# A change to a kernel

A Trainium2 kernel in Tile for eight cores. Each change is traced through the code before it is run; then its result is given, and at the end why.

## The inputs

From the reference program:

~~~python
kernel_name = 'mk_pixart_resid_d1_seqx_r2_48d257'
~~~

The reference program's inputs, by name, type and shape, before any split over the cores:

~~~text
x: bfloat16 [8, 512, 512]
ctx_1024: bfloat16 [8, 512, 512]
cond_1024: bfloat16 [8, 512]
L0_xcond_fusion_W: bfloat16 [512, 1024]
L0_xcond_fusion_b: bfloat16 [512]
L0_xcond_ln_gamma: bfloat16 [512]
L0_xcond_ln_beta: bfloat16 [512]
L0_ffn_W_fc: bfloat16 [2048, 512]
L0_ffn_ln_w: bfloat16 [2048]
L0_ffn_ln_b: bfloat16 [2048]
L0_ffn_W_proj: bfloat16 [512, 2048]
~~~

## The kernel

This version passes the check below.

~~~python
import concourse.bass as bass
import concourse.tile as tile
from concourse import mybir
from concourse.masks import make_identity
from concourse.replica_groups import PhysicalAddress, get_dma_mask_from_physical, logical_to_physical_core_id
AF = mybir.ActivationFunctionType
ALU = mybir.AluOpType
BF = mybir.dt.bfloat16
F32 = mybir.dt.float32
ET = mybir.EngineType
MESH = ("core_a", "core_b", "hbm")
def input_shard_spec():
    return {
        "x": (MESH, None, None),
        "L0_xcond_fusion_W": (MESH, None),
        "L0_xcond_fusion_b": (MESH,),
        "L0_ffn_W_fc": (MESH, None),
        "L0_ffn_W_proj": (None, MESH),
        "L0_ffn_ln_w": (MESH,),
        "L0_ffn_ln_b": (MESH,),
    }
def kernel(tc, ins, outs):
    nc = tc.nc
    out = outs[0]
    x, ctx, cond = ins["x"], ins["ctx_1024"], ins["cond_1024"]
    gam, bet = ins["L0_xcond_ln_gamma"], ins["L0_xcond_ln_beta"]
    GROUPS = [list(range(8))]
    pid = nc.sync.partition_id()
    with tc.sbuf_pool(name="cst", bufs=1) as cst, \
            tc.sbuf_pool(name="sm", bufs=4) as sm, \
            tc.psum_pool(name="pu", bufs=1) as pu:
        wk_cm = tc.sbuf_pool(name="wka", bufs=2)
        wk = wk_cm.__enter__()
        def ps_bf(tag="prep", bufs=1):
            return pu.tile([128, 1024], BF, name=tag, bufs=bufs)
        def ps_f(tag="prep", bufs=1):
            return pu.tile([128, 512], F32, name=tag, bufs=bufs)
        def ps_u(d):
            return ps_f("u%d" % d, 2)
        x_sb = cst.tile([128, 4, 512], BF, name="x_sb")
        xv = x[0].rearrange("(t p) d -> p t d", p=128)
        nc.scalar.dma_start(out=x_sb[:, 0:2, :], in_=xv[:, 0:2, :])
        nc.sync.dma_start(out=x_sb[:, 2:4, :], in_=xv[:, 2:4, :])
        ctx0 = wk.tile([128, 4, 512], BF, name="big0", bufs=1)
        nc.scalar.dma_start(out=ctx0[:], in_=ctx[0].rearrange("(t p) i -> p t i", p=128))
        lA = pid // 4 + 1
        rowu = (pid % 4) * 128
        wall = cst.tile([128, 2, 512], BF, name="wall")
        gcol = cst.tile([128, 4], BF, name="gcol")
        bcol_ = cst.tile([128, 4], BF, name="bcol")
        c0row = cst.tile([128, 512], BF, name="c0row")
        gb2 = cst.tile([128, 512], BF, name="gb2")
        nc.gpsimd.memset(c0row[:], 0.0)
        nc.gpsimd.memset(gb2[:], 0.0)
        cbc = cst.tile([128, 3], BF, name="cbc")
        wfu = cst.tile([64, 2, 512], BF, name="wfu")
        fc_mine = cst.tile([128, 2, 512], BF, name="fc_mine")
        pr_mine = cst.tile([128, 4, 256], BF, name="pr_mine")
        lnw = cst.tile([128, 2], BF, name="lnw")
        lnb = cst.tile([128, 2], BF, name="lnb")
        def ld(o, i):
            nc.sync.dma_start(out=o, in_=i)
        ld(wall[:, 0, :], ctx[bass.ds(lA, 1), bass.ds(rowu, 128), :].rearrange("l p i -> p (l i)"))
        ld(gcol[:], gam.rearrange("(t p) -> p t", p=128))
        ld(c0row[0:1, :], cond[0:1, :])
        ld(fc_mine[:], ins["L0_ffn_W_fc"].rearrange("(t p) d -> p t d", p=128))
        ld(pr_mine[:], ins["L0_ffn_W_proj"].rearrange("(t p) h -> p t h", p=128))
        ld(wall[:, 1, :], ctx[3, bass.ds(rowu, 128), :])
        ld(wfu[:], ins["L0_xcond_fusion_W"].rearrange("p (l i) -> p l i", l=2))
        ld(bcol_[:], bet.rearrange("(t p) -> p t", p=128))
        ld(cbc[:, 0:1], cond[bass.ds(lA, 1), bass.ds(rowu, 128)].rearrange("l p -> p l"))
        ld(cbc[:, 1:2], cond[3:4, bass.ds(rowu, 128)].rearrange("l p -> p l"))
        ld(cbc[0:64, 2:3], ins["L0_xcond_fusion_b"].rearrange("(p o) -> p o", o=1))
        ld(gb2[0:1, :], gam.rearrange("(o h) -> o h", o=1))
        ld(gb2[1:2, :], bet.rearrange("(o h) -> o h", o=1))
        ld(lnw[:], ins["L0_ffn_ln_w"].rearrange("(t p) -> p t", p=128))
        ld(lnb[:], ins["L0_ffn_ln_b"].rearrange("(t p) -> p t", p=128))
        ident = cst.tile([128, 128], BF, name="ident")
        make_identity(nc, ident[:])
        identf = cst.tile([128, 128], F32, name="identf")
        ones = cst.tile([128, 512], BF, name="ones")
        nc.vector.memset(ones[:], 1.0)
        warm = sm.tile([128, 1], BF, name="warm", bufs=1)
        nc.scalar.activation(warm[:], ones[:, 0:1], AF.Sigmoid)
        wp = ps_f("res1")
        for _ in range(6):
            nc.tensor.matmul(wp[:], ones[:, 0:128], ones[:], start=True, stop=True)
        def keep_warm(n):
            for _ in range(n):
                nc.tensor.matmul(wp[:], ones[:, 0:128], ones[:], start=True, stop=True)
        def dummies(n):
            p = ps_f()
            for _ in range(n):
                nc.tensor.matmul(p[:], ones[:, 0:128], ones[:], start=True, stop=True)
        inv512 = cst.tile([128, 1], BF, name="inv512")
        nc.vector.memset(inv512[:], 1.0 / 512)
        inv2048 = cst.tile([128, 1], BF, name="inv2048")
        nc.vector.memset(inv2048[:], 1.0 / 2048)
        onesf = cst.tile([128, 128], F32, name="onesf")
        nc.gpsimd.memset(onesf[:], 1.0)
        mhalf = cst.tile([128, 8], F32, name="mhalf")
        nc.gpsimd.memset(mhalf[:], -0.5)
        dg = cst.tile([128, 4, 128], BF, name="dg")
        gf = cst.tile([128, 4], F32, name="gf")
        cT_m = cst.tile([128, 2, 4, 128], BF, name="cT_m")
        fu_m = cst.tile([128, 2, 4, 64], BF, name="fu_m")
        cTA = cst.tile([128, 8, 4, 128], BF, name="cTA")
        cTB = cst.tile([128, 8, 4, 128], BF, name="cTB")
        fusT = cst.tile([128, 8, 2, 4, 64], BF, name="fusT")
        brow0_m = cst.tile([2, 128], BF, name="brow0_m")
        brow0 = cst.tile([128, 8, 128], BF, name="brow0")
        brow_m = cst.tile([2, 192], BF, name="brow_m")
        brow = cst.tile([128, 8, 192], BF, name="brow")
        nc.gpsimd.memset(brow0[:], 0.0)
        nc.gpsimd.memset(brow[:], 0.0)
        nbt = {}
        for i in range(8):
            nbt[i] = cst.tile([128, 256], BF, name="nbt%d" % i)
        fcT_m = cst.tile([128, 4, 256], BF, name="fcT_m")
        fcT = cst.tile([128, 8, 4, 256], BF, name="fcT")
        prT_m = cst.tile([128, 2, 512], BF, name="prT_m")
        prT = cst.tile([128, 8, 2, 512], BF, name="prT")
        asum_m = cst.tile([128, 2], F32, name="asum_m")
        asum = cst.tile([128, 8, 2], F32, name="asum")
        cc_m = cst.tile([128, 4, 2], F32, name="cc_m")
        ccg = cst.tile([128, 8, 4, 2], F32, name="ccg")
        cc_cm = tc.collective(replica_groups=GROUPS, sems=9,
                              shared_outs=[cTA[:], cTB[:], fusT[:], brow0[0:2], brow[0:2], fcT[:], prT[:], asum[:], ccg[:]])
        cc = cc_cm.__enter__()
        if True:
            S = cc.sems
            def gather(dst, src, pat, sem):
                cc.remote_dma_broadcast_einops(dst, src, remote_sem=sem, repeat=pat)
                cc.wait_inc(sem, 16, acquire=[dst])
            def rstd_of(var, n):
                ve = sm.tile([128, 4], F32, name="ve")
                nc.vector.tensor_scalar(ve[:, 0:n], var, 1e-5, None, ALU.add)
                rs = sm.tile([128, 4], F32, name="rs")
                nc.gpsimd.tensor_tensor(rs[:, 0:n], ve[:, 0:n], mhalf[:, 0:n], ALU.pow)
                return rs
            order = tc.manual_schedule(engines={ET.DVE, ET.Activation, ET.PE, ET.Pool})
            order.__enter__()
            idn = cst.tile([128, 128], BF, name="idn")
            cb = cst.tile([128, 3, 2], BF, name="cb")
            bt2 = cst.tile([128, 4, 2], BF, name="bt2")
            ng = cst.tile([128, 4], BF, name="ng")
            wT = wk.tile([128, 3, 512], BF, name="wT", bufs=1)
            W0 = cst.tile([128, 4, 512], BF, name="W0")
            c12 = cst.tile([128, 2, 512], F32, name="c12")
            xb = cst.tile([128, 4, 512], BF, name="xb")
            wb = cst.tile([128, 2, 2], BF, name="wb")
            lnwf = cst.tile([128, 2], F32, name="lnwf")
            th = cst.tile([128, 2], F32, name="th")
            nth = cst.tile([128, 2], F32, name="nth")
            st6 = sm.tile([128, 4, 6], F32, name="bst")
            mv = sm.tile([128, 4, 2], F32, name="mv")
            xn = wk.tile([128, 4, 512], BF, name="big1", bufs=1)
            xT = {c: cst.tile([128, 4, 256], BF, name="xT%d" % c) for c in range(2)}
            def bn(t):
                nc.vector.bn_stats(st6[:, t, :], x_sb[:, t, :])
                nc.vector.bn_aggr(mv[:, t, :], st6[:, t, :])
            def xnorm(t, rs):
                nc.vector.tensor_scalar(xn[:, t, :], x_sb[:, t, :], mv[:, t, 0:1], rs[:, t % 2:t % 2 + 1], ALU.subtract, ALU.mult)
            def w0_T(kp):
                p = ps_bf(("prep", "res0")[kp])
                for i in range(2):
                    for t in range(4):
                        nc.tensor.transpose(p[:, i * 512 + t * 128:i * 512 + (t + 1) * 128],
                                            ctx0[:, t, (kp * 2 + i) * 128:(kp * 2 + i + 1) * 128], ident[:])
                return p
            def xT_T(c):
                p = ps_bf("u1", 2)
                for k in range(4):
                    for t in range(2):
                        o = k * 256 + t * 128
                        nc.tensor.transpose(p[:, o:o + 128], xn[:, 2 * c + t, k * 128:(k + 1) * 128], ident[:])
                return p
            def row_T(u):
                p = ps_bf(("res0", "res0", "prep")[u])
                if u < 2:
                    for k in range(4):
                        nc.tensor.transpose(p[:, k * 128:(k + 1) * 128], wall[:, u, k * 128:(k + 1) * 128], ident[:])
                else:
                    for i in range(2):
                        for k in range(4):
                            o = (i * 4 + k) * 64
                            nc.tensor.transpose(p[:, o:o + 64], wfu[:, i, k * 128:(k + 1) * 128], ident[0:64, 0:64])
                return p
            bn(0)
            bn(1)
            rs01 = rstd_of(mv[:, 0:2, 1], 2)
            bn(2)
            xnorm(0, rs01)
            xnorm(1, rs01)
            bn(3)
            rs23 = rstd_of(mv[:, 2:4, 1], 2)
            pA, pB = w0_T(0), w0_T(1)
            nc.scalar.copy(W0[:, 0:2, :], pA[:])
            nc.vector.tensor_copy(W0[:, 2:4, :], pB[:])
            nc.gpsimd.tensor_copy(gf[:], gcol[:])
            for h in range(4):
                nc.gpsimd.tensor_scalar(dg[:, h, :], ident[:], gf[:, h:h + 1], None, ALU.mult)
            nc.gpsimd.tensor_scalar(ng[:], gcol[:], -1.0 / 512, None, ALU.mult)
            p = xT_T(0)
            nc.vector.tensor_copy(xT[0][:, 0:2, :], p[:, 0:512])
            nc.scalar.copy(xT[0][:, 2:4, :], p[:, 512:1024])
            keep_warm(2)
            xnorm(2, rs23)
            xnorm(3, rs23)
            p = row_T(0)
            nc.scalar.copy(wT[:, 0, :], p[:, 0:512])
            nc.gpsimd.memset(cb[:], 0.0)
            nc.gpsimd.memset(bt2[:], 0.0)
            nc.gpsimd.tensor_copy(cb[:, 0:2, 0], cbc[:, 0:2])
            nc.gpsimd.tensor_copy(cb[0:64, 2, 0:1], cbc[0:64, 2:3])
            nc.gpsimd.tensor_copy(bt2[:, :, 1], bcol_[:])
            def unit(u, dst):
                q = ps_f(("res1", "res0", "res1")[u])
                n, parts = (128, 1) if u < 2 else (64, 2)
                for i in range(parts):
                    o = i * 256
                    for k in range(4):
                        rhs = wT[:, u, o + k * n:o + (k + 1) * n].rearrange("p (o f) -> p o f", o=1).to_broadcast([128, 4, n])
                        nc.tensor.matmul(q[:, o:o + 4 * n], ng[:, k:k + 1].to_broadcast([128, 128]), rhs, start=(k == 0), stop=False)
                    for k in range(4):
                        sl = slice(o + k * n, o + (k + 1) * n)
                        nc.tensor.matmul(q[:, sl], dg[:, k, :], wT[:, u, sl], start=False, stop=(k == 3))
                nc.scalar.copy(dst, q[:])
            def bias_mm(o, u):
                nc.tensor.matmul(o, cb[:, u, :], ident[:], start=True, stop=False)
                for k in range(4):
                    nc.tensor.matmul(o, bt2[:, k, :], wT[:, u, k * 128:(k + 1) * 128], start=False, stop=(k == 3))
            def bias_row0():
                p = ps_f()
                bias_mm(p[0:2, 0:128], 0)
                nc.scalar.copy(brow0_m[:], p[0:2, 0:128])
            def bias_rows():
                p = ps_f()
                bias_mm(p[0:2, 0:128], 1)
                nc.tensor.matmul(p[0:2, 128:192], cb[0:64, 2, :], ident[0:64, 0:64], start=True, stop=False)
                for i in range(8):
                    nc.tensor.matmul(p[0:2, 128:192], bt2[:, i % 4, :], wT[:, 2, i * 64:(i + 1) * 64], start=False, stop=(i == 7))
                nc.scalar.copy(brow_m[:], p[0:2, 0:192])
            def abs_sum(k):
                w = (fc_mine, pr_mine)[k]
                junk = wk.tile([128, 1024], BF, name="qpos", bufs=1)
                nc.scalar.activation(junk[:], w[:], AF.Abs, accum_out=asum_m[:, k:k + 1])
            def identities():
                nc.gpsimd.tensor_copy(identf[:], ident[:])
                nc.gpsimd.tensor_scalar(idn[:], ident[:], 0.5, None, ALU.mult)
            def thresholds():
                as2 = sm.tile([128, 2], F32, name="as2")
                nc.vector.tensor_reduce(as2[:], asum[:].rearrange("p r f -> p f r"), mybir.AxisListType.X, ALU.add)
                thp = ps_f()
                nc.tensor.matmul(thp[:, 0:2], onesf[:], as2[:], start=True, stop=True)
                nc.vector.tensor_scalar(th[:], thp[:, 0:2], 0.5 / (2048 * 512), 0.5e-6, ALU.mult, ALU.add)
                nc.vector.tensor_scalar(th[:], th[:], 1.0 + 2.0 ** -22, None, ALU.mult)
                nc.vector.tensor_scalar(nth[:], th[:], -1.0, None, ALU.mult)
            sg = {}
            def signs(w, i, j):
                if i == 0 and j == 0:
                    sg[w] = wk.tile([128, 2, 1024], BF, name="big%d" % w, bufs=1)
                src = (fc_mine, pr_mine)[w]
                sl = slice(j * 512, (j + 1) * 512)
                nc.scalar.activation(sg[w][:, i, sl], src[:].rearrange("p a b -> p (a b)")[:, sl], AF.Sign, bias=(nth, th)[i][:, w:w + 1])
            def sgn_T(p, po, w, o):
                for i in range(2):
                    nc.tensor.matmul(p[:, po:po + 128], sg[w][:, i, o:o + 128], idn[:], start=(i == 0), stop=(i == 1))
            fcp = {}
            def fc_T(kp):
                p = fcp[kp] = ps_f()
                for k in range(2):
                    for t in range(2):
                        sgn_T(p, k * 256 + t * 128, 0, t * 512 + (kp * 2 + k) * 128)
            def fc_C(kp):
                nc.scalar.copy(fcT_m[:, kp * 2:kp * 2 + 2, :], fcp[kp][:])
            def ln_cols():
                nc.vector.tensor_copy(wb[:, :, 0], lnw[:])
                nc.vector.tensor_copy(wb[:, :, 1], lnb[:])
                nc.vector.tensor_copy(lnwf[:], lnw[:])
            prQd = {}
            prp = {}
            def pr_T(j):
                p = prp[j] = ps_f()
                for t in range(4):
                    sgn_T(p, t * 128, 1, t * 256 + j * 128)
            def pr_C(j):
                if j == 0:
                    prQd[0] = wk.tile([128, 2, 512], BF, name="qpos", bufs=1)
                nc.scalar.copy(prQd[0][:, j, :], prp[j][:])
            def pr_M(j):
                nc.scalar.mul(prT_m[:, j, :], prQd[0][:, j, :], lnwf[:, j:j + 1])
            def cc_cols():
                ccp = ps_f()
                prQ = prQd[0]
                for dt in range(4):
                    for j in range(2):
                        nc.tensor.matmul(ccp[:, dt * 2:dt * 2 + 2], prQ[:, j, dt * 128:(dt + 1) * 128], wb[:, j, :], start=(j == 0), stop=(j == 1))
                nc.vector.tensor_copy(cc_m[:], ccp[:, 0:8])
            ccs = cst.tile([128, 8], F32, name="ccs")
            def c_row(q):
                bc = ps_f("res%d" % q)
                for dt in range(4):
                    nc.tensor.matmul(bc[:, dt * 128:(dt + 1) * 128], ccs[:, dt * 2 + q:dt * 2 + q + 1].to_broadcast([128, 128]), identf[:], start=True, stop=True)
                nc.scalar.copy(c12[:, q, :], bc[:])
            fbt = {}
            def f_bias():
                p = ps_f()
                nc.tensor.matmul(p[:], ones[:, 0:128], brow[:, :, 128:192], start=True, stop=True)
                fbt[0] = wk.tile([128, 1, 512], BF, name="fbt", bufs=1)
                nc.scalar.copy(fbt[0][:, 0, :], p[:])
            def x_bias(q):
                sl = slice(2 * q, 2 * q + 2)
                nc.vector.tensor_tensor(xb[:, sl, :], x_sb[:, sl, :], fbt[0][:].to_broadcast([128, 2, 512]), ALU.add)
            inp = {(d, c): xT[c] for d in range(2) for c in range(2)}
            nbp = {}
            rfin, rsfin = {}, {}
            for d in range(2):
                rsfin[d] = cst.tile([128, 4], F32, name="rsf%d" % d)
            stt = pu.tile([128, 2, 256], F32, name="st", bufs=1)
            def wcol(l, k, h):
                if l == 0:
                    return W0[:, k, h * 128:(h + 1) * 128]
                if l == 3:
                    return cTB[:, h, k, :]
                return cTA[:, (l - 1) * 4 + h, k, :]
            def bcol(l, h):
                if l == 3:
                    return brow[:, h, 0:128]
                return brow0[:, (l - 1) * 4 + h, :]
            steps = {}
            class Step:
                def __init__(self, i):
                    self.i = i
                    self.l, self.ci, self.d = i // 4, (i % 4) // 2, i % 2
                    self.c = self.ci if self.d == 0 else 1 - self.ci
                    self.own_gates = i < 2 or i >= 4
                    self.gt = {} if self.own_gates else steps[3 - i].gt
                    self.u, self.sc, self.sq = {}, {}, {}
                def g_pe(self, hp, i):
                    l, d, c = self.l, self.d, self.c
                    if i == 0:
                        self.u[hp] = ps_u(d)
                    h = hp * 2 + i
                    us = self.u[hp][:, i * 256:(i + 1) * 256]
                    brw = c0row[:, h * 128:(h + 1) * 128] if l == 0 else bcol(l, h)
                    nc.tensor.matmul(us, brw, ones[:, 0:256], start=True, stop=False)
                    for k in range(4):
                        nc.tensor.matmul(us, wcol(l, k, h), inp[d, c][:, k, :], start=False, stop=(k == 3))
                def g_act(self, hp):
                    self.g_at(hp)
                    self.g_z(hp)
                def g_at(self, hp):
                    u = self.u[hp]
                    a_t = wk.tile([128, 512], F32, name="a_t", bufs=8)
                    b_t = wk.tile([128, 512], BF, name="b_t", bufs=8)
                    th_ = wk.tile([128, 512], BF, name="th_", bufs=3)
                    nc.scalar.activation(a_t[:], u[:], AF.Sigmoid, scale=-1.0)
                    nc.scalar.activation(th_[:], u[:], AF.Tanh)
                    self.gt[hp] = [a_t, b_t, th_, None]
                def g_z(self, hp):
                    if hp == 0:
                        z = wk.tile([128, 512], BF, name="z")
                        nc.scalar.activation(z[:], self.u[hp][:], AF.Sigmoid)
                        self.gt[hp][3] = z
                def d_max(self, hp):
                    a_t = self.gt[hp][0]
                    nc.vector.tensor_scalar(a_t[:], a_t[:], 1e-8, None, ALU.max)
                def d_mul(self, hp):
                    a_t, b_t, th_, z = self.gt[hp]
                    if hp == 0:
                        (nc.vector if self.i < 2 else nc.gpsimd).tensor_tensor(b_t[:], z[:], th_[:], ALU.mult)
                    else:
                        nc.vector.scalar_tensor_tensor(b_t[:], a_t[:], 1.0, th_[:], ALU.subtract, ALU.mult)
                def scan(self, hp, i):
                    l, d = self.l, self.d
                    a_t, b_t = self.gt[hp][0:2]
                    if hp == 0 and i == 0:
                        pool = cst if l == 3 else wk
                        self.r = pool.tile([128, 4, 256], BF, name="r%d%d%s" % (d, self.c, "f" if l == 3 else ""))
                    if i == 0:
                        self.sc[hp] = self.r[:, hp * 2:hp * 2 + 2, :] if l == 0 else wk.tile([128, 2, 256], BF, name="sc", bufs=6)
                    last = 255 if d == 0 else 0
                    init = 0.0 if self.ci == 0 else steps[self.i - 2].sc[hp][:, i, last:last + 1]
                    op1 = ALU.add if hp == 0 else ALU.subtract
                    dst, a, b = self.sc[hp][:, i, :], a_t[:, i * 256:(i + 1) * 256], b_t[:, i * 256:(i + 1) * 256]
                    if d == 1:
                        dst, a, b = dst[:, ::-1], a[:, ::-1], b[:, ::-1]
                    nc.vector.tensor_tensor_scan(dst, a, b, init, ALU.mult, op1)
                def r_pe(self, hp):
                    if self.l == 0:
                        return
                    d, c = self.d, self.c
                    self.rp = ps_f("res%d" % d)
                    nc.tensor.matmul(self.rp[:], ident[:], self.sc[hp][:].rearrange("p a b -> p (a b)"), start=True, stop=False)
                    for i in range(2):
                        h = hp * 2 + i
                        sl = slice(i * 256, (i + 1) * 256)
                        nc.tensor.matmul(self.rp[:, sl], dg[:, h, :], self.tin[:, h, :], start=False, stop=False)
                        nc.tensor.matmul(self.rp[:, sl], gb2[:, h * 128:(h + 1) * 128], self.nbin[:], start=False, stop=(i == 1))
                def r_act(self, hp):
                    self.r_cp(hp)
                    self.r_sq(hp)
                def r_cp(self, hp):
                    if self.l == 3:
                        rfin[self.d, self.c] = self.r
                    if self.l > 0:
                        nc.scalar.copy(self.r[:, hp * 2:hp * 2 + 2, :], self.rp[:])
                def r_sq(self, hp):
                    self.sq[hp] = wk.tile([128, 2, 256], BF, name="sq", bufs=6)
                    rr_ = self.r[:, hp * 2:hp * 2 + 2, :]
                    if self.i * 2 + hp in (1, 3, 5, 7, 28, 29, 30, 31):
                        nc.scalar.activation(self.sq[hp][:], rr_, AF.Square)
                    else:
                        nc.gpsimd.tensor_tensor(self.sq[hp][:], rr_, rr_, ALU.mult)
                def stats(self):
                    st = stt[:, self.d, :]
                    for sb in range(2):
                        bl = slice(sb * 128, (sb + 1) * 128)
                        for k in range(4):
                            nc.tensor.matmul(st[:, sb:sb + 1], self.r[:, k, bl], inv512[:], start=(k == 0), stop=(k == 3))
                        for k in range(4):
                            nc.tensor.matmul(st[:, 2 + sb:3 + sb], self.sq[k // 2][:, k % 2, bl], inv512[:], start=(k == 0), stop=(k == 3))
                def t_ss(self):
                    self.ss = sm.tile([128, 4], F32, name="ss")
                    nc.vector.tensor_copy(self.ss[:], stt[:, self.d, 0:4])
                def t_m2(self):
                    self.m2 = sm.tile([128, 2], F32, name="m2")
                    nc.vector.tensor_tensor(self.m2[:], self.ss[:, 0:2], self.ss[:, 0:2], ALU.mult)
                def t_ve(self):
                    ve = sm.tile([128, 2], F32, name="vs")
                    nc.vector.scalar_tensor_tensor(ve[:], self.ss[:, 2:4], 1e-5, self.m2[:], ALU.add, ALU.subtract)
                    if self.l == 3:
                        nc.gpsimd.tensor_tensor(rsfin[self.d][:, 2 * self.c:2 * self.c + 2], ve[:], mhalf[:, 0:2], ALU.pow)
                        return
                    self.AB = sm.tile([128, 2, 3], BF, name="AB")
                    nc.gpsimd.memset(self.AB[:, :, 2], 1.0)
                    nc.gpsimd.tensor_tensor(self.AB[:, :, 0], ve[:], mhalf[:, 0:2], ALU.pow)
                def t_ab(self):
                    if self.l == 3:
                        return
                    nc.vector.scalar_tensor_tensor(self.AB[:, :, 1], self.ss[:, 0:2], -1.0, self.AB[:, :, 0], ALU.mult, ALU.mult)
                def t_bc(self):
                    if self.l == 3:
                        return
                    for sb in range(2):
                        nc.tensor.matmul(stt[:, self.d, sb * 128:(sb + 1) * 128], self.AB[:, sb, 0:1].to_broadcast([128, 128]), ident[:], start=True, stop=True)
                def t_bcs(self):
                    if self.l == 3:
                        return
                    self.bcs = wk.tile([128, 1, 256], BF, name="bcs", bufs=4)
                    nc.scalar.copy(self.bcs[:, 0, :], stt[:, self.d, :])
                def t_t(self):
                    if self.l == 3:
                        return
                    tt = wk.tile([128, 4, 256], BF, name="t%d%d" % (self.d, self.c))
                    nc.vector.tensor_tensor(tt[:], self.r[:], self.bcs[:].to_broadcast([128, 4, 256]), ALU.mult)
                    inp[self.d, self.c] = tt
                def t_nrow(self):
                    if self.l == 3:
                        return
                    for sb in range(2):
                        nc.tensor.matmul(stt[0:2, self.d, sb * 128:(sb + 1) * 128], self.AB[:, sb, 1:3], ident[:], start=True, stop=True)
                def t_nb(self):
                    if self.l == 3:
                        return
                    nb = nbt[(self.d * 2 + self.c) * 2 + self.l % 2]
                    nc.scalar.copy(nb[0:2, :], stt[0:2, self.d, :])
                    nbp[self.d, self.c] = nb
            def get(i):
                return steps.get(i)
            def rows12():
                p1, p2 = row_T(1), row_T(2)
                nc.scalar.copy(wT[:, 1, :], p1[:, 0:512])
                nc.scalar.copy(wT[:, 2, :], p2[:, 0:512])
            extra = {
                1: [lambda: rows12(), lambda: unit(1, cT_m[:, 1, :, :])],
                2: [lambda: identities(), lambda: ln_cols(), lambda: abs_sum(0)],
                3: [lambda: bias_rows(), lambda: abs_sum(1)],
                4: [lambda: unit(2, fu_m[:])],
                5: [lambda: thresholds()],
                8: [lambda: fc_T(0)],
                9: [lambda: fc_T(1)],
                10: [lambda: f_bias()],
                12: [lambda: pr_T(0)],
                13: [lambda: pr_T(1), lambda: x_bias(1)],
                14: [lambda: x_bias(0)],
            }
            acts = {6: lambda: signs(0, 0, 0), 7: lambda: signs(0, 1, 0), 8: lambda: signs(0, 0, 1),
                    9: lambda: fc_C(0), 10: lambda: fc_C(1),
                    11: lambda: signs(1, 1, 0), 12: lambda: signs(1, 1, 1), 13: lambda: pr_C(0), 14: lambda: pr_C(1)}
            late = {7: lambda: signs(0, 1, 1), 9: lambda: signs(1, 0, 0), 11: lambda: signs(1, 0, 1), 13: lambda: pr_M(0)}
            mid = {
                3: lambda: gather(cTB[:], cT_m[:, 1, :, :], "R p k f -> S p R k f", S[1]),
                4: lambda: gather(asum[:], asum_m[:], "R p f -> S p R f", S[4]),
                6: lambda: gather(brow[0:2, :, :], brow_m[:], "R p f -> S p R f", S[3]),
                5: lambda: gather(fusT[:], fu_m[:], "R p l k f -> S p R l k f", S[2]),
                11: lambda: gather(fcT[:], fcT_m[:], "R p k f -> S p R k f", S[5]),
            }
            S0 = steps[0] = Step(0)
            S0.g_pe(0, 0)
            S0.g_pe(0, 1)
            S0.g_act(0)
            p = xT_T(1)
            S0.d_max(0)
            nc.vector.tensor_copy(xT[1][:, 0:2, :], p[:, 0:512])
            nc.vector.tensor_copy(xT[1][:, 2:4, :], p[:, 512:1024])
            S0.g_pe(1, 0)
            S0.g_pe(1, 1)
            S0.g_act(1)
            unit(0, cT_m[:, 0, :, :])
            gather(cTA[:], cT_m[:, 0, :, :], "R p k f -> S p R k f", S[0])
            for i in range(8):
                nc.gpsimd.memset(nbt[i][:], 0.0)
            for i in range(15):
                A, B, C = steps[i], get(i - 1), get(i - 2)
                N = None
                if i + 1 < 16:
                    steps[i + 1] = Step(i + 1)
                    N = steps[i + 1] if steps[i + 1].own_gates else None
                    if steps[i + 1].l > 0:
                        steps[i + 1].tin, steps[i + 1].nbin = inp[steps[i + 1].d, steps[i + 1].c], nbp[steps[i + 1].d, steps[i + 1].c]
                M = mid.get(i)
                if B:
                    B.r_pe(1)
                if A.own_gates and i:
                    A.d_max(0)
                L = C if i != 2 else None
                if L:
                    L.t_ss()
                if A.own_gates and i < 2:
                    A.d_mul(0)
                if N:
                    N.g_pe(0, 0)
                    N.g_pe(0, 1)
                if i == 0:
                    bias_row0()
                A.scan(0, 0)
                if L:
                    L.t_m2()
                A.scan(0, 1)
                if L:
                    L.t_ve()
                if B:
                    B.r_act(1)
                if i in acts:
                    acts[i]()
                if A.own_gates:
                    A.d_mul(1)
                    A.d_max(1)
                if i == 1:
                    B.stats()
                    B.t_ss()
                    B.t_m2()
                    B.t_ve()
                if C:
                    C.t_ab()
                A.r_pe(0)
                if i == 2:
                    dummies(2)
                if N:
                    N.g_at(0)
                if C:
                    C.t_bc()
                    C.t_bcs()
                if N:
                    N.g_pe(1, 0)
                    N.g_z(0)
                    if i:
                        N.d_mul(0)
                A.r_cp(0)
                A.r_sq(0)
                if i == 0:
                    gather(brow0[0:2, :, :], brow0_m[:], "R p f -> S p R f", S[8])
                if M:
                    M()
                A.scan(1, 0)
                A.scan(1, 1)
                if C:
                    C.t_t()
                if N:
                    N.g_pe(1, 1)
                if B and i != 1:
                    B.stats()
                if C:
                    C.t_nrow()
                if N:
                    N.g_act(1)
                if C:
                    C.t_nb()
                if i in late:
                    late[i]()
                for f in extra.get(i, ()):
                    f()
        A, B = steps[15], steps[14]
        X2 = {}
        x2T, acc, fp = {}, {}, {}
        g = {1: [cTA[:, 0:4].rearrange("p a k f -> p (a k f)").rearrange("p (h s) -> p h s", h=8),
                 cTA[:, 4:8].rearrange("p a k f -> p (a k f)").rearrange("p (h s) -> p h s", h=8)],
             0: [t[:].rearrange("p a f -> p (a f)").rearrange("p (h s) -> p h s", h=8) for t in (W0, x_sb)]}
        for s_, t in ((1, fc_mine[:].rearrange("p a f -> p (a f)")), (0, pr_mine[:].rearrange("p a f -> p (a f)"))):
            x2T[s_] = t.rearrange("p (k s) -> p k s", k=4)
        xn2v = cT_m[:].rearrange("p a k f -> p (a k f)")
        def x2(t):
            return X2[t // 2][:, t % 2, :]
        def f_pe(d, t, tag, bufs=2):
            f = ps_f(tag, bufs)
            fp[d, t] = f
            for k in range(4):
                nc.tensor.matmul(f[:], rfin[d, t // 2][:, k, (t % 2) * 128:(t % 2 + 1) * 128], fusT[:, :, d, k, :], start=(k == 0), stop=(k == 3))
        def f_st(d, t, first):
            nc.vector.scalar_tensor_tensor(x2(t), fp[d, t][:], rsfin[d][:, t:t + 1], xb[:, t, :] if first else x2(t), ALU.mult, ALU.add)
        nrm = {}
        def bnx(t):
            st6 = sm.tile([128, 6], F32, name="bst2")
            mv = sm.tile([128, 2], F32, name="mv2")
            nc.vector.bn_stats(st6[:], x2(t))
            nc.vector.bn_aggr(mv[:], st6[:])
            nrm[t] = (mv, rstd_of(mv[:, 1:2], 1))
        def xn2(t):
            mv, rs = nrm[t]
            nc.vector.tensor_scalar(xn2v[:, (t % 2) * 512:(t % 2 + 1) * 512], x2(t), mv[:, 0:1], rs[:, 0:1], ALU.subtract, ALU.mult)
        def x2_T(t, tag, bufs=1):
            p = ps_bf(tag, bufs)
            for k in range(4):
                o = (t % 2) * 512 + k * 128
                nc.tensor.transpose(p[:, k * 128:(k + 1) * 128], xn2v[:, o:o + 128], ident[:])
            nc.scalar.copy(x2T[t // 2][:, :, (t % 2) * 128:(t % 2 + 1) * 128], p[:, 0:512])
        def ffn1_h(s, hg, ip):
            gg = g[s][hg // 2][:, hg % 2 * 4:hg % 2 * 4 + 4, :]
            u = pu.tile([128, 2, 256], F32, name="u%d" % ip, bufs=2)
            for i in range(2):
                h = hg * 4 + ip * 2 + i
                for k in range(4):
                    nc.tensor.matmul(u[:, i, :], fcT[:, h // 2, k, (h % 2) * 128:(h % 2 + 1) * 128], x2T[s][:, k, :], start=(k == 0), stop=(k == 3))
            nc.scalar.activation(gg[:, ip * 2:ip * 2 + 2, :], u[:], AF.Gelu)
        def ffn1(s, hg):
            gg = g[s][hg // 2][:, hg % 2 * 4:hg % 2 * 4 + 4, :]
            ffn1_h(s, hg, 0)
            ffn1_h(s, hg, 1)
            if hg == 0:
                acc[s] = (wk.tile([128, 4, 256], BF, name="t0%d" % s), wk.tile([128, 4, 256], BF, name="t1%d" % s))
                nc.scalar.activation(acc[s][1][:], gg, AF.Square)
        def ffn1_acc(s, hg):
            gg = g[s][hg // 2][:, hg % 2 * 4:hg % 2 * 4 + 4, :]
            accg, accq = acc[s]
            sq = wk.tile([128, 4, 256], BF, name="r0%d" % (hg % 2))
            nc.scalar.activation(sq[:], gg, AF.Square)
            nc.vector.tensor_tensor(accg[:], g[s][0][:, 0:4, :] if hg == 1 else accg[:], gg, ALU.add)
            nc.vector.tensor_tensor(accq[:], accq[:], sq[:], ALU.add)
        nr = {}
        def ffn_stats(s):
            accg, accq = acc[s]
            st = ps_f()
            for b in range(2):
                for q, a_ in enumerate((accg, accq)):
                    for k in range(4):
                        nc.tensor.matmul(st[:, q * 2 + b:q * 2 + b + 1], a_[:, k, b * 128:(b + 1) * 128], inv2048[:], start=(k == 0), stop=(k == 3))
            nm = sm.tile([128, 2], F32, name="nm")
            nc.vector.tensor_scalar(nm[:], st[:, 0:2], -1.0, None, ALU.mult)
            m2 = sm.tile([128, 2], F32, name="m2b")
            nc.vector.tensor_tensor(m2[:], nm[:], nm[:], ALU.mult)
            ve = sm.tile([128, 2], F32, name="veb")
            nc.vector.scalar_tensor_tensor(ve[:], st[:, 2:4], 1e-5, m2[:], ALU.add, ALU.subtract)
            rr = sm.tile([128, 2], F32, name="rrb")
            nc.gpsimd.tensor_tensor(rr[:], ve[:], mhalf[:, 0:2], ALU.pow)
            nr[s] = (nm, rr)
        for q in (1, 0):
            X2[q] = wk.tile([128, 2, 512], F32, name="big%d" % q, bufs=1)
        P = steps[13]
        B.r_pe(1)
        A.d_max(0)
        P.t_ss()
        A.scan(0, 0)
        P.t_m2()
        B.r_act(1)
        A.scan(0, 1)
        P.t_ve()
        f_pe(1, 2, "u1")
        f_pe(1, 3, "u1")
        B.stats()
        A.r_pe(0)
        A.d_mul(1)
        A.d_max(1)
        A.scan(1, 0)
        f_pe(0, 2, "u0")
        f_pe(0, 3, "u0")
        B.t_ss()
        B.t_m2()
        B.t_ve()
        f_st(1, 2, True)
        f_st(1, 3, True)
        A.r_act(0)
        nc.scalar.activation(warm[:], A.sq[0][:, 0, 0:1], AF.Gelu)
        pr_M(1)
        f_st(0, 2, False)
        f_st(0, 3, False)
        A.scan(1, 1)
        bnx(2)
        bnx(3)
        gather(prT[:], prT_m[:], "R p j f -> S p R j f", S[6])
        f_pe(0, 0, "u1")
        f_pe(0, 1, "u1")
        A.r_pe(1)
        A.r_act(1)
        f_pe(1, 0, "res0", 1)
        f_pe(1, 1, "res1", 1)
        xn2(2)
        xn2(3)
        x2_T(2, "u0", 2)
        x2_T(3, "u0", 2)
        A.stats()
        f_st(0, 0, True)
        f_st(0, 1, True)
        ffn1(1, 0)
        A.t_ss()
        A.t_m2()
        A.t_ve()
        f_st(1, 0, False)
        bnx(0)
        f_st(1, 1, False)
        bnx(1)
        cc_cols()
        gather(ccg[:], cc_m[:], "R p j f -> S p R j f", S[7])
        xn2(0)
        xn2(1)
        ffn1(1, 1)
        ffn1_acc(1, 1)
        ffn1(1, 2)
        ffn1_acc(1, 2)
        ffn1_h(1, 3, 0)
        x2_T(0, "res0")
        x2_T(1, "res1")
        ffn1_h(1, 3, 1)
        ffn1_acc(1, 3)
        cc_cm.__exit__(None, None, None)
        ffn1(0, 0)
        ffn_stats(1)
        nc.vector.tensor_reduce(ccs[:], ccg[:].rearrange("p r j f -> p (j f) r"), mybir.AxisListType.X, ALU.add)
        ffn1(0, 1)
        ffn1_acc(0, 1)
        c_row(1)
        ffn1(0, 2)
        ffn1_acc(0, 2)
        c_row(0)
        for t in (2, 3, 0, 1):
            nc.gpsimd.tensor_tensor(x2(t), x2(t), c12[:, 1, :], ALU.add)
        ffn1(0, 3)
        ffn1_acc(0, 3)
        fcf = fcT[:].rearrange("p r k f -> p (r k f)")
        ogv = {2: fusT[:].rearrange("p r l k f -> p r (l k f)"), 3: cTB[:].rearrange("p r k f -> p r (k f)"),
               0: fcf[:, 0:4096].rearrange("p (r f) -> p r f", r=8), 1: fcf[:, 4096:8192].rearrange("p (r f) -> p r f", r=8)}
        omv = {}
        with tc.collective(replica_groups=GROUPS, sems=4, shared_outs=[fusT[:], cTB[:], fcT[:]]) as cc:
            S = cc.sems
            for n, t in enumerate((2, 3, 0, 1)):
                s, tb = t // 2, t % 2
                nm, rr = nr[s]
                o = ps_u(t % 2)
                for h in range(16):
                    nc.tensor.matmul(o[:], g[s][h // 8][:, h % 8, tb * 128:(tb + 1) * 128], prT[:, h // 2, h % 2, :], start=(h == 0), stop=(h == 15))
                if n == 0:
                    ffn_stats(0)
                t1 = wk.tile([128, 512], F32, name="a_t", bufs=8)
                om = omv[t] = xT[s][:, tb * 2:tb * 2 + 2, :].rearrange("p a f -> p (a f)")
                nc.vector.scalar_tensor_tensor(t1[:], c12[:, 0, :], nm[:, tb:tb + 1], o[:], ALU.mult, ALU.add)
                nc.vector.scalar_tensor_tensor(om, t1[:], rr[:, tb:tb + 1], x2(t), ALU.mult, ALU.add)
            order.__exit__(None, None, None)
            for arm in tc.SwitchCoreId([ET.Pool, ET.SP], n=512):
                rank = arm.logical % 8
                phys = [logical_to_physical_core_id(arm.logical - rank + r, arm.node_id_4, trn_type="TRN2") for r in range(8)]
                me = int(arm) % 128
                dst = PhysicalAddress.from_phys(phys[0])
                masks = [get_dma_mask_from_physical(p, phys[0]) for p in phys]
                if rank == 0:
                    cc.wait_entry_barrier(synchronizes=[fusT[:], cTB[:], fcT[:]])
                for n, t in enumerate((2, 3, 0, 1)):
                    rows = slice(t * 128, (t + 1) * 128)
                    if rank:
                        cc.remote_dma(ogv[t][:, rank, :], omv[t], remote_sem=S[t], pid=dst.pnc, routing_id=arm.pa.rid, dma_engine_mask=masks[rank])
                    else:
                        nc.sync.dma_start(out=out[0, rows, :], in_=omv[t])
                        cc.wait_inc(S[t], sum(bin(m).count("1") for m in masks[1:]), acquire=[ogv[t]])
                        nc.sync.dma_start(out=out[1:8, rows, :].rearrange("b p d -> p b d"), in_=ogv[t][:, 1:8, :])
        wk_cm.__exit__(None, None, None)
~~~

## The check

Each version is built for the chip and then run in the instruction-level simulator with its race detector on. The run must end, and the outputs must be finite and agree with the reference within bounds. A version can fail by a data race, a semaphore race, a deadlock, NaN or inf, wrong values, a read of memory that it has not written, or a refusal by the build. The simulator fills memory that was never written with NaN and refuses most reads of bytes that still belong to an earlier tile. Tile gives a tile its slot at its first write; tiles of one tag take their slots in the order in which the code first writes them, while other ready work may be reordered; a deadlock over slots is found when the kernel is built.

## Change 1, to the kernel above

~~~diff
--- before.py
+++ after.py
@@ -196,7 +196,7 @@
             rs23 = rstd_of(mv[:, 2:4, 1], 2)
             pA, pB = w0_T(0), w0_T(1)
             nc.scalar.copy(W0[:, 0:2, :], pA[:])
-            nc.vector.tensor_copy(W0[:, 2:4, :], pB[:])
+            nc.scalar.copy(W0[:, 2:4, :], pB[:])
             nc.gpsimd.tensor_copy(gf[:], gcol[:])
             for h in range(4):
                 nc.gpsimd.tensor_scalar(dg[:, h, :], ident[:], gf[:, h:h + 1], None, ALU.mult)
@@ -204,7 +204,6 @@
             p = xT_T(0)
             nc.vector.tensor_copy(xT[0][:, 0:2, :], p[:, 0:512])
             nc.scalar.copy(xT[0][:, 2:4, :], p[:, 512:1024])
-            keep_warm(2)
             xnorm(2, rs23)
             xnorm(3, rs23)
             p = row_T(0)
@@ -263,9 +262,11 @@
                 src = (fc_mine, pr_mine)[w]
                 sl = slice(j * 512, (j + 1) * 512)
                 nc.scalar.activation(sg[w][:, i, sl], src[:].rearrange("p a b -> p (a b)")[:, sl], AF.Sign, bias=(nth, th)[i][:, w:w + 1])
+            def sgn_add(w, j):
+                sl = slice(j * 512, (j + 1) * 512)
+                nc.gpsimd.tensor_tensor(sg[w][:, 0, sl], sg[w][:, 0, sl], sg[w][:, 1, sl], ALU.add)
             def sgn_T(p, po, w, o):
-                for i in range(2):
-                    nc.tensor.matmul(p[:, po:po + 128], sg[w][:, i, o:o + 128], idn[:], start=(i == 0), stop=(i == 1))
+                nc.tensor.matmul(p[:, po:po + 128], sg[w][:, 0, o:o + 128], idn[:], start=True, stop=True)
             fcp = {}
             def fc_T(kp):
                 p = fcp[kp] = ps_f()
@@ -298,10 +299,16 @@
                         nc.tensor.matmul(ccp[:, dt * 2:dt * 2 + 2], prQ[:, j, dt * 128:(dt + 1) * 128], wb[:, j, :], start=(j == 0), stop=(j == 1))
                 nc.vector.tensor_copy(cc_m[:], ccp[:, 0:8])
             ccs = cst.tile([128, 8], F32, name="ccs")
+            cch = cst.tile([128, 2, 8], BF, name="cch")
+            def c_split():
+                nc.vector.tensor_reduce(ccs[:], ccg[:].rearrange("p r j f -> p (j f) r"), mybir.AxisListType.X, ALU.add)
+                nc.vector.tensor_copy(cch[:, 0, :], ccs[:])
+                nc.vector.tensor_tensor(cch[:, 1, :], ccs[:], cch[:, 0, :], ALU.subtract)
             def c_row(q):
                 bc = ps_f("res%d" % q)
                 for dt in range(4):
-                    nc.tensor.matmul(bc[:, dt * 128:(dt + 1) * 128], ccs[:, dt * 2 + q:dt * 2 + q + 1].to_broadcast([128, 128]), identf[:], start=True, stop=True)
+                    for k in range(2):
+                        nc.tensor.matmul(bc[:, dt * 128:(dt + 1) * 128], cch[:, k, dt * 2 + q:dt * 2 + q + 1].to_broadcast([128, 128]), ident[:], start=(k == 0), stop=(k == 1))
                 nc.scalar.copy(c12[:, q, :], bc[:])
             fbt = {}
             def f_bias():
@@ -474,28 +481,28 @@
                 nc.scalar.copy(wT[:, 1, :], p1[:, 0:512])
                 nc.scalar.copy(wT[:, 2, :], p2[:, 0:512])
             extra = {
-                1: [lambda: rows12(), lambda: unit(1, cT_m[:, 1, :, :])],
-                2: [lambda: identities(), lambda: ln_cols(), lambda: abs_sum(0)],
-                3: [lambda: bias_rows(), lambda: abs_sum(1)],
-                4: [lambda: unit(2, fu_m[:])],
-                5: [lambda: thresholds()],
-                8: [lambda: fc_T(0)],
-                9: [lambda: fc_T(1)],
-                10: [lambda: f_bias()],
+                1: [lambda: rows12(), lambda: abs_sum(1), lambda: unit(1, cT_m[:, 1, :, :])],
+                2: [lambda: identities(), lambda: ln_cols(), lambda: bias_rows(), lambda: unit(2, fu_m[:])],
+                3: [lambda: thresholds()],
+                7: [lambda: fc_T(0)],
+                6: [lambda: f_bias()],
+                8: [lambda: fc_T(1)],
                 12: [lambda: pr_T(0)],
                 13: [lambda: pr_T(1), lambda: x_bias(1)],
                 14: [lambda: x_bias(0)],
             }
-            acts = {6: lambda: signs(0, 0, 0), 7: lambda: signs(0, 1, 0), 8: lambda: signs(0, 0, 1),
-                    9: lambda: fc_C(0), 10: lambda: fc_C(1),
-                    11: lambda: signs(1, 1, 0), 12: lambda: signs(1, 1, 1), 13: lambda: pr_C(0), 14: lambda: pr_C(1)}
-            late = {7: lambda: signs(0, 1, 1), 9: lambda: signs(1, 0, 0), 11: lambda: signs(1, 0, 1), 13: lambda: pr_M(0)}
+            acts = {1: lambda: abs_sum(0),
+                    4: lambda: signs(0, 0, 0), 5: lambda: signs(0, 1, 0), 6: lambda: signs(0, 1, 1),
+                    7: lambda: signs(1, 0, 0), 8: lambda: fc_C(0), 9: lambda: fc_C(1),
+                    10: lambda: signs(1, 1, 1), 13: lambda: pr_C(0), 14: lambda: pr_C(1)}
+            late = {5: lambda: signs(0, 0, 1), 7: lambda: signs(1, 1, 0), 9: lambda: signs(1, 0, 1), 13: lambda: pr_M(0)}
+            padd = {5: lambda: sgn_add(0, 0), 6: lambda: sgn_add(0, 1), 8: lambda: sgn_add(1, 0), 10: lambda: sgn_add(1, 1)}
             mid = {
+                2: lambda: gather(asum[:], asum_m[:], "R p f -> S p R f", S[4]),
                 3: lambda: gather(cTB[:], cT_m[:, 1, :, :], "R p k f -> S p R k f", S[1]),
-                4: lambda: gather(asum[:], asum_m[:], "R p f -> S p R f", S[4]),
-                6: lambda: gather(brow[0:2, :, :], brow_m[:], "R p f -> S p R f", S[3]),
-                5: lambda: gather(fusT[:], fu_m[:], "R p l k f -> S p R l k f", S[2]),
-                11: lambda: gather(fcT[:], fcT_m[:], "R p k f -> S p R k f", S[5]),
+                4: lambda: (gather(brow[0:2, :, :], brow_m[:], "R p f -> S p R f", S[3]),
+                            gather(fusT[:], fu_m[:], "R p l k f -> S p R l k f", S[2])),
+                10: lambda: gather(fcT[:], fcT_m[:], "R p k f -> S p R k f", S[5]),
             }
             S0 = steps[0] = Step(0)
             S0.g_pe(0, 0)
@@ -572,6 +579,8 @@
                 A.r_sq(0)
                 if i == 0:
                     gather(brow0[0:2, :, :], brow0_m[:], "R p f -> S p R f", S[8])
+                if i in padd:
+                    padd[i]()
                 if M:
                     M()
                 A.scan(1, 0)
@@ -736,7 +745,7 @@
         cc_cm.__exit__(None, None, None)
         ffn1(0, 0)
         ffn_stats(1)
-        nc.vector.tensor_reduce(ccs[:], ccg[:].rearrange("p r j f -> p (j f) r"), mybir.AxisListType.X, ALU.add)
+        c_split()
         ffn1(0, 1)
         ffn1_acc(0, 1)
         c_row(1)
@@ -750,36 +759,36 @@
         fcf = fcT[:].rearrange("p r k f -> p (r k f)")
         ogv = {2: fusT[:].rearrange("p r l k f -> p r (l k f)"), 3: cTB[:].rearrange("p r k f -> p r (k f)"),
                0: fcf[:, 0:4096].rearrange("p (r f) -> p r f", r=8), 1: fcf[:, 4096:8192].rearrange("p (r f) -> p r f", r=8)}
-        omv = {}
-        with tc.collective(replica_groups=GROUPS, sems=4, shared_outs=[fusT[:], cTB[:], fcT[:]]) as cc:
+        om = {}
+        pieces = [(2, 0, 512), (3, 0, 512), (0, 0, 512), (1, 0, 256), (1, 256, 256)]
+        with tc.collective(replica_groups=GROUPS, sems=5, shared_outs=[fusT[:], cTB[:], fcT[:]]) as cc:
             S = cc.sems
-            for n, t in enumerate((2, 3, 0, 1)):
+            for n, (t, c0, cn) in enumerate(pieces):
                 s, tb = t // 2, t % 2
                 nm, rr = nr[s]
-                o = ps_u(t % 2)
+                o = ps_u(n % 2)
                 for h in range(16):
-                    nc.tensor.matmul(o[:], g[s][h // 8][:, h % 8, tb * 128:(tb + 1) * 128], prT[:, h // 2, h % 2, :], start=(h == 0), stop=(h == 15))
+                    nc.tensor.matmul(o[:, 0:cn], g[s][h // 8][:, h % 8, tb * 128:(tb + 1) * 128], prT[:, h // 2, h % 2, c0:c0 + cn], start=(h == 0), stop=(h == 15))
                 if n == 0:
                     ffn_stats(0)
                 t1 = wk.tile([128, 512], F32, name="a_t", bufs=8)
-                om = omv[t] = xT[s][:, tb * 2:tb * 2 + 2, :].rearrange("p a f -> p (a f)")
-                nc.vector.scalar_tensor_tensor(t1[:], c12[:, 0, :], nm[:, tb:tb + 1], o[:], ALU.mult, ALU.add)
-                nc.vector.scalar_tensor_tensor(om, t1[:], rr[:, tb:tb + 1], x2(t), ALU.mult, ALU.add)
+                om[n] = xT[s][:, tb * 2:tb * 2 + 2, :].rearrange("p a f -> p (a f)")[:, c0:c0 + cn]
+                nc.vector.scalar_tensor_tensor(t1[:, 0:cn], c12[:, 0, c0:c0 + cn], nm[:, tb:tb + 1], o[:, 0:cn], ALU.mult, ALU.add)
+                nc.vector.scalar_tensor_tensor(om[n], t1[:, 0:cn], rr[:, tb:tb + 1], x2(t)[:, c0:c0 + cn], ALU.mult, ALU.add)
             order.__exit__(None, None, None)
             for arm in tc.SwitchCoreId([ET.Pool, ET.SP], n=512):
                 rank = arm.logical % 8
                 phys = [logical_to_physical_core_id(arm.logical - rank + r, arm.node_id_4, trn_type="TRN2") for r in range(8)]
-                me = int(arm) % 128
                 dst = PhysicalAddress.from_phys(phys[0])
                 masks = [get_dma_mask_from_physical(p, phys[0]) for p in phys]
                 if rank == 0:
                     cc.wait_entry_barrier(synchronizes=[fusT[:], cTB[:], fcT[:]])
-                for n, t in enumerate((2, 3, 0, 1)):
-                    rows = slice(t * 128, (t + 1) * 128)
+                for n, (t, c0, cn) in enumerate(pieces):
+                    rows, cols = slice(t * 128, (t + 1) * 128), slice(c0, c0 + cn)
                     if rank:
-                        cc.remote_dma(ogv[t][:, rank, :], omv[t], remote_sem=S[t], pid=dst.pnc, routing_id=arm.pa.rid, dma_engine_mask=masks[rank])
+                        cc.remote_dma(ogv[t][:, rank, cols], om[n], remote_sem=S[n], pid=dst.pnc, routing_id=arm.pa.rid, dma_engine_mask=masks[rank])
                     else:
-                        nc.sync.dma_start(out=out[0, rows, :], in_=omv[t])
-                        cc.wait_inc(S[t], sum(bin(m).count("1") for m in masks[1:]), acquire=[ogv[t]])
-                        nc.sync.dma_start(out=out[1:8, rows, :].rearrange("b p d -> p b d"), in_=ogv[t][:, 1:8, :])
+                        nc.sync.dma_start(out=out[0, rows, cols], in_=om[n])
+                        cc.wait_inc(S[n], sum(bin(m).count("1") for m in masks[1:]), acquire=[ogv[t][:, :, cols]])
+                        nc.sync.dma_start(out=out[1:8, rows, cols].rearrange("b p d -> p b d"), in_=ogv[t][:, 1:8, cols])
         wk_cm.__exit__(None, None, None)
~~~

### Trace

1. Hunks in order.
 - W0's second half: `nc.scalar.copy(W0[:, 2:4, :], pB[:])` replaces the VectorE copy. PSUM tag res0, SBUF W0.
 - `keep_warm(2)` is gone; it wrote `wp` (tag res1).
 - `sgn_add` (Pool) adds sg[w][:,1] into sg[w][:,0]; `sgn_T` becomes one matmul.
 - New `cch` [128,2,8] BF, `c_split`, and `c_row` with two bf16 matmuls per dt.
 - `extra`, `acts`, `late`, `mid` are re-timed; `padd` is new and runs before `M()`.
 - The output has five pieces, `sems=5`, `ps_u(n % 2)`, column slices and S[n]; `me` is dropped.

2. W0 copy. pB is bf16 [128,1024], and ScalarE may read PSUM in any dtype. The Act order becomes copy pA, copy pB, half of xT[0], wT. Could PE block? `row_T(0)` takes res0 and must wait for the copy of pB. That copy needs only the `w0_T(1)` transposes, issued on PE earlier. `xT_T(0)` takes u1. No ring of waits forms.

3. keep_warm. `wp` now ends with the first six matmuls. The next res1 tile is `unit(0)`'s q, written later on PE. Nothing read `wp`.

4. abs_sum and asum. Trip i=1: `acts[1]` runs abs_sum(0), writing asum_m[:,0:1]; extra 1 runs rows12, then abs_sum(1), writing asum_m[:,1:2], then unit(1). Tag qpos has one buffer: both junk tiles are written on Act in code order, with no other reader, so the second gets its slot when the first instruction ends. The third qpos user is prQd at acts 13. `mid[2]` gathers asum_m into asum after both columns are written. extra 3 then runs `thresholds`, reading asum; `wait_inc(sem, 16, acquire=[dst])` orders the arrival. Each semaphore still serves one gather: S[0] cTA, S[4] asum, S[1] cTB, S[3] brow, S[2] fusT, S[5] fcT, S[6] prT, S[7] ccg, S[8] brow0.

5. Sources of the other early gathers. unit(1) writes cT_m[:,1] at extra 1; `mid[3]` sends it. bias_rows and unit(2) run at extra 2, reading wT[:,1] and wT[:,2] from rows12 at extra 1, and cb, bt2, ng, dg from before the loop. `mid[4]` is a tuple whose two calls both execute, sending brow_m and fu_m, both written at extra 2. Readers: f_bias at extra 6 reads brow[...,128:192] after mid 4. fusT is first read by `f_pe(1, 2, "u1")` after the loop. Every core issues the gathers in the same order, so no core waits on a gather another has put behind it.

6. Signs, by hand. i=3 extra: th, nth. i=4 acts: signs(0,0,0) creates sg[0] in big0, last read as ctx0 by w0_T. i=5 acts: signs(0,1,0); then `padd[5]` sgn_add(0,0) needs [0,0:512] and [1,0:512], both now written. late 5: signs(0,0,1). i=6 acts: signs(0,1,1); padd 6 adds columns 512:1024, both written. i=7 acts: signs(1,0,0) creates sg[1] in big1, whose xn was read by xT_T(1) before the loop; late 7: signs(1,1,0). i=8 padd: sgn_add(1,0). i=9 late: signs(1,0,1). i=10 acts: signs(1,1,1), padd: sgn_add(1,1). All eight sign quarters appear once, and no half is added before both parts exist.

7. Are the values kept? The summed signs lie in {-2,-1,0,1,2}, exact in bf16, and idn is 0.5·I, so one matmul gives what the two accumulated. The Pool add has both inputs and its output in SBUF, in place at the same addresses, so no PSUM operand reaches GpSimd. Each core handles its own partitions.

8. fc and pr consumers. fc_T(0) at extra 7 reads sg[0][:,0] at t*512+k*128 with t=0,1, after padd 5 and 6. fc_C(0) is in acts 8, fc_T(1) in extra 8, fc_C(1) in acts 9, the fcT gather in mid 10. Tag prep has one buffer: f_bias at extra 6 is copied by Act immediately; fc_T(0) is freed at acts 8, before fc_T(1) in PE order; fc_T(1) is freed at acts 9; pr_T(0) comes at extra 12, pr_C(0) at acts 13, pr_T(1) at extra 13, pr_C(1) at acts 14. At trip 2, prep goes to dummies (no reader) and then bias_rows, copied at once; at trip 3 to thresholds, read by DVE at once. No prep holder awaits a later PE instruction.

9. Other PSUM tags at the moved places. unit(2) takes res1 at extra 2; its copy follows directly on Act. The first r_pe with l>0 is step 4, so res0 and res1 are free by then. The six tags fill 1+1+1+2+2+1 = 8 banks, unchanged.

10. `c_split`. tensor_reduce writes ccs in fp32, DVE rounds it into cch[:,0], then subtracts into cch[:,1]. hi+lo keeps about 16 bits of mantissa. It follows `cc_cm.__exit__` and the gather into ccg, as the replaced reduce did. Could `start=(k == 0)` on dt=1 destroy dt=0? The Trainium skill's PSUM page states that first_mm clears the bank's bits, not its data. For each dt the k=0 and k=1 matmuls are adjacent, so dt=0 is complete before dt=1 clears; k=1 finds its own columns' bits set and adds. The operands are bf16 on both sides, with a zero-step stationary as t_bc has. Product: out[m,n] = cch[n,k,col], summed over k. Correct.

11. Output matmuls. The pieces n=0..4 take u0,u1,u0,u1,u0. The third u0 tile (n=4) needs the slot of n=0, freed by that piece's first DVE op, which waits on nothing from n=4. Only columns 0:cn of o are written and read. `nr[0]` comes from ffn_stats(0) at n=0, before n=2 uses it. t1 takes five of eight a_t slots. Piece 3 writes xT[0][:,2:4] columns 0:256 and piece 4 columns 256:512, disjoint; their old readers (l=0 gates) are long past.

12. Remote part. Each sender raises S[n] once per piece; rank 0 waits for the bit count over masks[1:], with five distinct semaphores for five pieces, so piece 4's increments cannot satisfy piece 3's wait. Could piece 4's arrival race with the store of piece 3? Piece 3's store reads ogv[1][:,1:8,0:256], piece 4 lands at columns 256:512 of the same rows: disjoint bytes. The acquire uses the same column slice as the store. The entry barrier covers fusT, cTB and fcT, with last reads in f_pe, wcol and ffn1(0,3). How many increments one remote_dma posts for a 256-column piece rests on the mask as for 512; the Trainium skill does not say otherwise for 128 partitions. `out[1:8, rows, cols]` stays within 512 columns.

13. Space and names. cch adds 32 bytes per partition, small. identf is still written but unread. `keep_warm` and `identities` remain defined; `me` has no reader in the arms.

14. Weighing. No fault was met. The riskiest new access is the split fourth tile, where piece 4's remote write lands beside piece 3's store; it closes with `remote_sem=S[n]` and `acquire=[ogv[t][:, :, cols]]` on disjoint columns. The next is sgn_add, closed by the code order of acts before padd. The forecast is a pass, with a residual doubt on the unseen bookkeeping of partial acquires.

Verdict before the run: it passes the check (chance of passing: 84 in 100).

### Result

The version passed the check.

## Why change 1 passed

A near version deadlocked:

~~~text
concourse.bass_interp.DeadlockException: Deadlock detected!
Tile prep_1153 (needed by I-1154, InstMatmult from kernel.py::316) is waiting for a slot of tag 'prep' (without tag= or offset=, a tile's tag is its name) of pool 'pu' (bufs=1); all of that tag's slots are held by prep_1148.
If the tiles on a line above must be live at the same time, raise bufs= for their tag or give some of them another tag.
Core 0, ins I-1156, InstTensorCopy from kernel.py::318 deadlocked waiting for instruction I-1154, InstMatmult from kernel.py::316 to complete in instruction I-1156
[cut]
~~~

From that version to this one:

~~~diff
--- before.py
+++ after.py
@@ -486,5 +486,6 @@
                 3: [lambda: thresholds()],
                 7: [lambda: fc_T(0)],
-                8: [lambda: fc_T(1), lambda: f_bias()],
+                6: [lambda: f_bias()],
+                8: [lambda: fc_T(1)],
                 12: [lambda: pr_T(0)],
                 13: [lambda: pr_T(1), lambda: x_bias(1)],
~~~

The fragile place is the one-slot PSUM tag `prep`, shared by `f_bias`, `fc_T(0)` and `fc_T(1)`. `fc_T` fills a slot in one trip's `extra`; its reader `fc_C` sits in the next trip's `acts`, on ScalarE.

Here `6: [lambda: f_bias()]` runs before any `fc_T`. The earlier holder, the `thresholds` tile of trip 3, is read by VectorE in that trip. `f_bias` then does its matmul and its own ScalarE copy, so the slot is free for `fc_T(0)` at 7. `fc_C(0)` in `acts` 8 precedes `fc_T(1)` in `extra` 8.

The near version had `8: [lambda: fc_T(1), lambda: f_bias()]`. Its message says `prep_1153`, needed by matmul I-1154, waits for the slot held by `prep_1148`, and copy I-1156 waits for I-1154. The numbers fit `fc_T(1)` followed by `f_bias`: 1149 to 1152, between the two tiles, are room for the four matmuls of `fc_T(1)`, and the copy stands two lines below its matmul, as in `f_bias`. `fc_C(1)`, which would free that slot, stands in `acts` 9, behind I-1156 on ScalarE, whose order `tc.manual_schedule` holds as written. The ring closes.

The code before this change had `f_bias` at 10, after `fc_C(1)` in `acts` 10. The deciding rule comes from the code and the message: `bufs=1`.

The trace in hindsight. Step 8 decided it: it walked every `prep` holder from trip 2 to 14 and found that "f_bias at extra 6 is copied by Act immediately" and that no holder awaits a later PE instruction. That is the ring the near version closed. The step's last sentence is too broad as worded: on ScalarE `fc_C(0)` stands behind the copy of `B.r_act(1)` in trip 8, which waits for `B.r_pe(1)`, a PE instruction later than `fc_T(0)`. What holds, and suffices, is that no holder awaits PE work at or behind the next holder's first matmul.

Step 12 is false in "rank 0 waits for the bit count over masks[1:]": `cc.wait_inc` executes nothing by default; rank 0's later accesses of `ogv[t][:, :, cols]` wait.

Step 12's increment count per piece rested on mask values that are not printed. The pass settles that doubt, and the one about partial acquires, for the simulator only. A run on a chip: not run.

To carry over. When a producer is moved between trips under a fixed engine order, list every holder of its one-buffer PSUM tag and check that neither the read freeing each holder nor anything before it on its engine's queue awaits, directly or through another engine, PE work at or behind the next holder's first matmul.
